# A change to a kernel

A Trainium2 kernel in raw Bass. Each change is traced through the code before it is run; then its result is given, and at the end why.

## The inputs

From the reference program:

~~~python
kernel_name = 'mk_adaln_ffn_d2_seqx_r4_3d198b'
~~~

The reference program's inputs, by name, type and shape:

~~~text
x: float32 [32, 64, 1024]
cond_128: float32 [32, 128]
fside_S_0: float32 [64]
L0_cond_W0: float32 [128, 128]
L0_cond_b0: float32 [128]
L0_cond_W1: float32 [128, 128]
L0_cond_b1: float32 [128]
L0_cond_W2: float32 [128, 8]
L0_cond_b2: float32 [8]
L0_cond_weight: float32 [8, 64, 64, 1]
L0_cond_bias_k: float32 [8, 64]
L0_ffn_weight: float32 [1024, 1024]
L0_ffn_bias: float32 [1024]
L0_ffn_gate_w: float32 [8, 1024]
L0_ffn_in_channel_scale: float32 [8, 1024]
L0_ffn_out_channel_scale: float32 [8, 1024]
L1_cond_weight: float32 [64, 16, 9]
L1_cond_c_weight: float32 [64, 128]
L1_ffn_W: float32 [1024, 1024]
L1_ffn_b: float32 [1024]
L1_ffn_Wq: float32 [256, 1024]
L1_ffn_Wk: float32 [256, 1024]
L1_ffn_A: float32 [8, 16, 1024]
L1_ffn_Bm: float32 [8, 1024, 16]
~~~

## The kernel

This version passes the check below. Parts that the changes do not touch are left out, as marked.

~~~python
from contextlib import ExitStack
import concourse.bass as bass
from concourse import mybir
F32 = mybir.dt.float32
F32R = mybir.dt.float32r
ALU = mybir.AluOpType
ACT = mybir.ActivationFunctionType
AX = mybir.AxisListType
P = 128
B, S, H = 32, 64, 1024
TILES = B * S // P
PAIRS = TILES // 2
L8 = H // P
HALF = 512
E = 8
K8 = 8
R = 16
DK = 32
GROUPS, CG, TAPS = 4, 16, 9
NBG = 2 * GROUPS
NB = P + 1
NQK = 2 * E * DK
NA = E * R
NH = (NQK + NA) // 2
NW = 2 * NH + HALF
EP = 32
C_W0, C_CT, C_B0, C_B1 = 0, 128, 160, 161
C_W1, C_W2, C_CW = 162, 290, 298
C_GATE, C_ID, C_SEL = 362, 618, 746
C_RLO, C_SLO, C_SSG = 754, 755, 756
C_END = 757
PRODUCTS = ((0, 0), (0, 1), (1, 0))
TURN_AT, BLOCK_AT, SUM_AT, CONV0_AT = 7, 18, 26, 4
LORA_AT = 11
R_B2, R_FS, R_BK = 0, 8, 72
R_HALF, R_TILE, R_END = 136, 264, 392
def adaln_ffn_kernel(nc, x, consts, rows, mix, wsign, scales, bias0, toep, tapin, wearly, wlate, bm, bias1, out):
    x1_dram = nc.dram_tensor("x1_scratch", (TILES * P, H), F32, kind="Internal").ap()
    rows_dram = nc.dram_tensor("token_rows_scratch", (2, B, S), F32, kind="Internal").ap()
    aggb_row = rows_dram[0:1].rearrange("a b s -> a (b s)")
    ctx_row = rows_dram[1:2].rearrange("a b s -> a (b s)")
    ctx = ExitStack()
    with ctx:
        def sb(name, shape, dt=F32):
            return ctx.enter_context(nc.sbuf_tensor(name, shape, dt))
        def sem(name):
            return ctx.enter_context(nc.semaphore(name))
        def sems(name):
            return [sem(f"{name}{p}") for p in range(2)]
        cst = sb("cst", [P, C_END])
        rws = sb("rws", [64, R_END])
        late = sb("late", [P, 2 * L8 * HALF], F32R)
        early = sb("early", [P, 2, L8, NW], F32R)
        lora = sb("lora", [P, 2, H], F32R)
# ... lines 55 to 57 left out
        scale_w = sb("scale_w", [P, HALF], F32R)
        parts = sb("parts", [P, 2, 2, L8, P], F32R)
        y_t = sb("y_t", [P, 2, L8, P])
        work = sb("work", [P, 3, H])
        xs = sb("xs", [P, 2, H])
# ... lines 63 to 65 left out
        mixes = sb("mixes", [P, 2, S, K8])
        agg = sb("agg", [P, 2, S])
        att_bc = sb("att_bc", [P, TILES, K8])
        bias_bc = sb("bias_bc", [P, H])
        row_bc = sb("row_bc", [P, 2, P])
        routing = sb("routing", [P, P])
        routing_hi = sb("routing_hi", [P, P], F32R)
        routing_t = sb("routing_t", [P, P], F32R)
        gate = sb("gate", [P, 64])
        logits_t = sb("logits_t", [P, P])
        qk = sb("qk", [P, 2, NQK // 2])
        wh = sb("wh", [P, NA])
        wh_t = sb("wh_t", [P, 2, P], F32R)
        hid = sb("hid", [P, 2, B])
        att = sb("att", [B, 64])
        att_t = sb("att_t", [K8, B])
        tok_rows = sb("tok_rows", [B, 2, S])
        signs = late[:, :].rearrange("p (c n) -> p c n", c=L8)
        wlate_s = late[:, :].rearrange("p (a c n) -> p a c n", a=2, c=L8)
        mix_w, weighted = mixes[:, 0, :, :], mixes[:, 1, :, :]
        z_t = y_t[:, 0, :, :]
        steps_in = xs[:, 1, :].rearrange("p (n q) -> p n q", n=NBG)
        pairs_in = mixes[:, :, :, :].rearrange("p a s k -> p (a s k)").rearrange("p (n q) -> p n q", n=NBG)
# ... lines 89 to 98 left out
        bank = [ctx.enter_context(nc.psum_tensor(f"bank{k}", [P, HALF], F32)) for k in range(8)]
# ... lines 100 to 127 left out
        first_rows_ready = sem("first_rows_ready")
        sign_loaded = [sem(f"sign_loaded{c}") for c in range(L8)]
        signs_ready = sem("signs_ready")
        agg_weighted = sem("agg_weighted")
        agg_ready = sem("agg_ready")
        scale_hi = sem("scale_hi")
        scale_ready = sem("scale_ready")
        y_done = sem("y_done")
        y_biased = sem("y_biased")
        logits_made = sem("logits_made")
        logits_copied = sem("logits_copied")
        logits_done = sem("logits_done")
        gate_max = sem("gate_max")
        gate_exp = sem("gate_exp")
        gate_rcp = sem("gate_rcp")
        routing_ready = sem("routing_ready")
        routing_turned = sem("routing_turned")
        routing_rounded = sem("routing_rounded")
        routing_split = sem("routing_split")
        in_scale_done = sem("in_scale_done")
        out_scale_done = sem("out_scale_done")
        u_ready = sem("u_ready")
        u_hi = sem("u_hi")
        first_scaled = sem("first_scaled")
# ... lines 152 to 192 left out
        def tile_rows(dram, t):
            return dram[bass.ds(t * P, P), :]
        @block.sync
        def _(sp):
            def load_x(i, p):
                sp.dma_start(xs[:, p, :], tile_rows(x, 2 * i + p)).then_inc(x_loaded[p], 16)
            def load_row(row, i, p, loaded):
                src = row[0:1, bass.ds((2 * i + p) * P, P)]
                sp.dma_start(row_bc[:, p, :], src.broadcast_to([P, P])).then_inc(loaded[p], 16)
            def load_stage(p, src, n):
                sp.dma_start(stage[:, p, 0:n], src).then_inc(stage_loaded[p], 16)
            def load_consts(k, lo, hi):
                sp.dma_start(cst[:, lo:hi], consts[:, lo:hi]).then_inc(consts_loaded[k], 16)
            def load_sign(c):
                sp.dma_start(sign_src[c], wsign[:, c, :]).then_inc(sign_loaded[c], 16)
# ... lines 208 to 221 left out
            def load_next(i, p, biased):
                sp.wait_ge(y_biased, biased)
                load_x(i, p)
                load_row(aggb_row, i, p, aggb_loaded)
            def load_again(i, p):
                sp.dma_start(resid[:, p, :], tile_rows(x, 2 * i + p)).then_inc(x_again_loaded[p], 16)
# ... lines 228 to 243 left out
            def store_x1(i, p):
                sp.wait_ge(x1_ready, 4 * i + 2 * p + 2)
                sp.dma_start(tile_rows(x1_dram, 2 * i + p), resid[:, p, :]).then_inc(x1_stored[p], 16)
            def replace_x1(i, p):
                store_x1(i, p)
                sp.wait_ge(x1_stored[p], 16 * (i + 1))
                load_again(i + 1, p)
            def next_chunk(i):
                sp.wait_ge(stage_hi[0], i + 1)
                sp.wait_ge(stage_lo[0], i + 1)
                load_stage(0, wearly[:, bass.ds(i + 1, 1), :].rearrange("p a n -> p (a n)"), NW)
# ... lines 255 to 260 left out
            late_i, last = PAIRS - 3, PAIRS - 1
            def load_raw(i, p, turned=False):
                sp.wait_ge(x1_stored[p], 16 * (i + 1))
                src = tile_rows(x1_dram, 2 * i + p).rearrange("(n c) (l q) -> l c n q", c=CG, l=L8)
# ... lines 265 to 299 left out
            def load_resid(i, p):
                sp.dma_start(resid[:, p, :], tile_rows(x1_dram, 2 * i + p)).then_inc(resid_loaded[p], 16)
# ... lines 302 to 304 left out
            def store_out(i, p, both):
                sp.wait_ge(out_ready, both)
                sp.dma_start(tile_rows(out, 2 * i + p), resid[:, p, :]).then_inc(out_stored[p], 16)
            def replace_out(i, p, first=False):
                both = 4 * i + 2 * p + 2
                sp.wait_ge(z_biased, both)
                if not first:
                    load_raw(i + 1, p)
                    load_raw(i + 1, p, True)
                load_row(ctx_row, i + 1, p, ctx_loaded)
                store_out(i, p, both)
                sp.wait_ge(out_stored[p], 16 * (i + 1))
                load_resid(i + 1, p)
# ... lines 318 to 330 left out
        def _(pe):
            mm = nc.tensor.matmul
            pe.wait_ge(consts_loaded[0], 16)
            mm(bank[0][:, 0:B], cst[:, C_W0:C_W0 + P], cst[:, C_CT:C_CT + B], start=True, stop=True).then_inc(mlp_done, 1)
            pe.wait_ge(consts_loaded[1], 16)
            pe.wait_ge(mlp_act, 1)
            mm(bank[0][:, B:2 * B], cst[:, C_W1:C_W1 + P], hid[:, 0, :], start=True, stop=True).then_inc(mlp_done, 1)
            pe.wait_ge(mlp_act, 2)
            mm(bank[2][0:B, 0:K8], hid[:, 1, :], cst[:, C_W2:C_W2 + K8], start=True, stop=True).then_inc(mlp_done, 1)
            mm(bank[7][0:B, 0:S], cst[:, C_CT:C_CT + B], cst[:, C_CW:C_CW + S], start=True, stop=True).then_inc(ctx_done, 1)
            pe.wait_ge(consts_loaded[2], 16)
            pe.wait_ge(att_tiled, 1)
            mm(bank[2][:, 0:P], rws[0:B, R_HALF:R_HALF + P], wh[0:B, :], start=True, stop=True).then_inc(att_spread, 1)
            pe.wait_ge(att_step, 4)
            nc.tensor.transpose(bank[3][0:K8, 0:B], att[:, 32:32 + K8], ident[0:B, 0:B]).then_inc(att_turned, 1)
            bias_k = rws[0:K8, R_BK:R_BK + S]
            def first_rows(p):
                pe.wait_ge(att_rep_ready, p + 1)
                for b in range(2 * p, 2 * p + 2):
                    last = mm(bank[4 + 2 * p][:, b * S:(b + 1) * S], att_rep[:, b, :], bias_k, start=True, stop=True)
                last.then_inc(first_rows_done, 1)
            first_rows(0)
            pe.wait_ge(att_t_ready, 1)
            mm(bank[5][0:B, 0:S], att_t[:, :], bias_k, start=True, stop=True).then_inc(aggb_done, 1)
            def inputs_of_y(i, p):
                pe.wait_ge(x_loaded[p], 16 * (i + 1))
                pe.wait_ge(agg_ready, 2 * i + p + 1)
            def product_y(i, p, chunks=range(L8)):
                for c in chunks:
                    for b in range(2):
                        for g in range(2):
                            at = c * P + g * S
                            rows = slice(b * S, (b + 1) * S)
                            made = mm(bank[b][g * S:(g + 1) * S, c * S:(c + 1) * S], xs[rows, p, at:at + S],
                                      agg[rows, p, :], start=True, stop=True)
                        if c == L8 - 1:
                            made.then_inc(y_done, 1)
            def product_logits(i, p, first_tile=False):
                pe.wait_ge(y_biased, 4 * i + 2 * p + 2)
                if not first_tile:
                    pe.wait_ge(gate_exp, 2 * i + p)
                for c in range(L8):
                    at = slice(EP * (c % 4), EP * (c % 4) + EP)
                    made = mm(bank[2][at, 0:P], cst[:, C_GATE + c * EP:C_GATE + (c + 1) * EP], y_t[:, p, c, :],
                              start=(c < 4), stop=(c >= 4))
                made.then_inc(logits_made, 1)
            def sum_logits(i, p, first_tile=False):
                pe.wait_ge(logits_copied, 2 * i + p + 1)
                if not first_tile:
                    pe.wait_ge(u_ready, 4 * i + 2 * p - 1)
                mm(bank[2][:, 0:E], logits_t[:, :], cst[:, C_SEL:C_SEL + E], start=True, stop=True).then_inc(logits_done, 1)
            def turn_routing(i, p, first_tile=False):
                pe.wait_ge(routing_ready, 2 * i + p + 1)
                if not first_tile:
                    pe.wait_ge(u_ready, 4 * i + 2 * p)
                nc.tensor.transpose(bank[3][:, 0:P], routing[:, :], ident).then_inc(routing_turned, 1)
            def product_scales(i, p, first_tile=False, copied=1):
                pe.wait_ge(routing_split, 2 * i + p + 1)
                pe.wait_ge(logits_copied, 2 * i + p + copied)
                if not first_tile:
                    pe.wait_ge(out_scale_ready, 4 * i + 2 * p)
                def out_scale(c):
                    rows = slice(64 + 32 * c, 96 + 32 * c)
                    mm(bank[6 + c][:, :], routing_t[rows, :], scale_w[rows, :], start=True,
                       stop=True).then_inc(out_scale_done, 1)
                for c in range(4):
                    for h in range(2):
                        rows = slice(32 * h, 32 * h + 32)
                        made = mm(bank[2 + h][:, c * P:(c + 1) * P], scale_w[rows, c * P:(c + 1) * P],
                                  routing_t[rows, :], start=True, stop=True)
                        if c == 3:
                            made.then_inc(in_scale_done, 1)
                    if c < 2 and not first_tile:
                        out_scale(c)
                if first_tile:
                    for c in range(2):
                        out_scale(c)
            def ffn0_step(i, p, k, first_tile=False):
                h, c, a = k // 16, k % 16 // 8 * 4 + k % 4, k % 8 // 4
                if k in (0, 8) and first_tile:
                    pe.wait_ge(first_hi, 1 + k // 8)
                if k in ((2, 10) if first_tile else (0, 8)):
                    pe.wait_ge(u_hi, 4 * i + 2 * p + 1 + k // 8)
                if k in (4, 12):
                    pe.wait_ge(u_lo, 4 * i + 2 * p + 1 + k // 8)
                if k % 16 == 0 and not first_tile:
                    pe.wait_ge(scaled, 4 * i + 2 * p - 1 + h)
                if first_tile and h == 0 and a == 0:
                    pe.wait_ge(signs_ready, c + 1)
                last = mm(bank[4 + h][:, :], parts[:, p, a, c, :], signs[:, c, h * HALF:(h + 1) * HALF],
                          start=(k % 16 == 0), stop=(k % 16 == 15))
                if k % 16 == 15:
                    last.then_inc(ffn0_done, 1)
            inputs_of_y(0, 0)
            product_y(0, 0)
            first_rows(1)
            product_logits(0, 0, True)
            sum_logits(0, 0, True)
            inputs_of_y(0, 1)
            product_y(0, 1, range(4))
            turn_routing(0, 0, True)
            pe.wait_ge(scale_ready, 1)
            product_scales(0, 0, True)
            product_y(0, 1, range(4, L8))
            def period0(i, p, one, two=None, three=None):
                for k in range(32):
                    if k == TURN_AT:
                        turn_routing(*one)
                    if k == BLOCK_AT:
                        if three:
                            inputs_of_y(*three)
                        if two:
                            product_logits(*two)
                        if three:
                            product_y(*three)
                        product_scales(*one, copied=2 if two else 1)
                    if k == SUM_AT and two:
                        sum_logits(*two)
                    ffn0_step(i, p, k)
            for k in range(32):
                if k == 6:
                    pe.wait_ge(u_ready, 1)
                    product_logits(0, 1)
                if k == 10:
                    inputs_of_y(1, 0)
                    sum_logits(0, 1)
                    product_y(1, 0)
                if k == 16:
                    turn_routing(0, 1)
                if k == 22:
                    inputs_of_y(1, 1)
                    product_logits(1, 0)
                    product_y(1, 1)
                    product_scales(0, 1, copied=2)
                if k == 28:
                    sum_logits(1, 0)
                ffn0_step(0, 0, k, True)
            period0(0, 1, (1, 0), (1, 1), (2, 0))
            with pe.Fori(1, PAIRS - 2) as i:
                period0(i, 0, (i, 1), (i + 1, 0), (i + 1, 1))
                period0(i, 1, (i + 1, 0), (i + 1, 1), (i + 2, 0))
            last_i = PAIRS - 1
            period0(last_i - 1, 0, (last_i - 1, 1), (last_i, 0), (last_i, 1))
            period0(last_i - 1, 1, (last_i, 0), (last_i, 1))
            period0(last_i, 0, (last_i, 1))
            def inputs_of_conv(i, p):
                pe.wait_ge(raw_loaded[p], (i + 1) * (16 * L8))
            def product_conv(p, other):
                low, high = slice(0, S), slice(S, P)
                steps = ((low, 1, slice(0, P)), (high, 0, slice(0, P)), (low, 0, low), (high, 1, high))
                for n in range(NBG):
                    for k, (rows, s, cols) in enumerate(steps):
                        into = (bank[n // 4], bank[other + n // 4])[k % 2]
                        at = (n % 4) * P
                        for g in range(2):
                            last = mm(into[g * S:(g + 1) * S, at + cols.start:at + cols.stop],
# ... lines 487 to 490 left out
            def inputs_of_filter(i, p):
                pe.wait_ge(conv_in_ready, 6 * i + 3 * p - 3)
            def product_filter(other):
                into = ((bank[0], bank[1]), (bank[other], bank[other + 1]))
                for n in range(NBG):
                    for a, src in enumerate((steps_in, pairs_in)):
                        for r in range(2):
                            rows = slice(r * S, (r + 1) * S)
                            for g in range(2):
                                last = mm(into[a][r][g * S:(g + 1) * S, n * S:(n + 1) * S],
                                          src[rows, n, g * S:(g + 1) * S], taps[rows, a, n % 4, :], start=True, stop=True)
                            if n == NBG - 1 and a == 1:
                                last.then_inc(conv_done, 1)
            for k in range(32):
                if k == CONV0_AT:
                    pe.wait_ge(y_biased, 2 * TILES)
                    pe.wait_ge(band_loaded, 16)
                    pe.wait_ge(pads_zeroed, 2)
                    pe.wait_ge(u_ready, 2 * TILES)
                    inputs_of_conv(0, 0)
                    product_conv(0, 2)
                ffn0_step(last_i, 1, k)
            def z_step(dst, w, p, k, close=True):
                c, (a, b) = k // 3, PRODUCTS[k % 3]
                return mm(dst, parts[:, p, a, c, :], w(b, c), start=(k == 0), stop=(close and k == 23))
            def period1(i, p, ni, q, late_ready=None):
                pe.wait_ge(z_hi, 4 * i + 2 * p + 2)
                pe.wait_ge(z_lo, 4 * i + 2 * p + 2)
# ... lines 519 to 547 left out
                def add_lora(h):
                    for k, (a, b) in enumerate(PRODUCTS):
                        last = mm(o[h][:, :], wh_t[:, a, :], lora[:, b, h * HALF:(h + 1) * HALF],
                                  start=False, stop=(k == 2))
                    last.then_inc(ffn1_done, 1)
# ... lines 553 to 563 left out
            pe.wait_ge(z_biased, 2)
            pe.wait_ge(u_ready, 2 * TILES)
            pe.wait_ge(taps_made, 5)
            period1(0, 0, 0, 1, True)
            def gates(i, p):
                pe.wait_ge(qk_mult, 2 * i + p)
                pe.wait_ge(z_biased, 4 * i + 2 * p + 2)
# ... lines 571 to 584 left out
        def _(act):
# ... lines 586 to 588 left out
            for k in range(2):
                act.wait_ge(mlp_done, k + 1)
                do(hid[:, k, :], bank[0][:, k * B:(k + 1) * B], ACT.Gelu,
                   bias=cst[:, C_B0 + k:C_B0 + k + 1]).then_inc(mlp_act, 1)
            act.wait_ge(att_step, 2)
            do(att[:, 16:16 + K8], att[:, 0:K8], ACT.Exp, bias=att[:, 8:9], accum_out=att[:, 9:10]).then_inc(att_exp, 1)
            act.wait_ge(att_turned, 1)
            def repeat_first(p):
                pair = bank[3][0:K8, 2 * p:2 * p + 2].rearrange("k (b a) -> k b a", a=1)
                do(att_rep[:, 2 * p:2 * p + 2, :], pair.broadcast_to([K8, 2, P]), ACT.Copy).then_inc(att_rep_ready, 1)
            def copy_first(p):
                act.wait_ge(first_rows_done, p + 1)
                do(row_bc[:, p, :], bank[4 + 2 * p][:, p * P:(p + 1) * P], ACT.Copy).then_inc(first_rows_ready, 1)
            repeat_first(0)
            do(att_t[:, :], bank[3][0:K8, 0:B], ACT.Copy).then_inc(att_t_ready, 1)
            repeat_first(1)
            copy_first(0)
            def take_signs(c):
                act.wait_ge(sign_loaded[c], 16)
                do(signs[:, c, :], sign_src[c], ACT.Sign).then_inc(signs_ready, 1)
            for c in range(2):
                take_signs(c)
            act.wait_ge(scales_loaded, 16)
            do(scale_w[:, :], bias_bc[:, 0:HALF], ACT.Copy, scale=cst[:, C_SSG:C_SSG + 1]).then_inc(scale_hi, 1)
            copy_first(1)
            take_signs(2)
            def copy_logits(i, p):
                act.wait_ge(logits_made, 2 * i + p + 1)
                do(logits_t[:, :], bank[2][:, 0:P], ACT.Copy).then_inc(logits_copied, 1)
            def gate_exps(i, p):
                act.wait_ge(gate_max, 2 * i + p + 1)
                do(gate[:, 8:16], bank[2][:, 0:E], ACT.Exp, bias=gate[:, 0:1], accum_out=gate[:, 1:2]).then_inc(gate_exp, 1)
            def spread_routing(i, p):
                act.wait_ge(gate_rcp, 2 * i + p + 1)
                do(routing[:, :].rearrange("p (a e) -> p a e", e=E),
                   gate[:, 8:16].rearrange("p (a e) -> p a e", a=1).broadcast_to([P, P // E, E]), ACT.Copy,
                   scale=gate[:, 4:5]).then_inc(routing_ready, 1)
            def round_routing(i, p):
                act.wait_ge(routing_turned, 2 * i + p + 1)
                do(routing_hi[:, :], bank[3][:, 0:P], ACT.Copy).then_inc(routing_rounded, 1)
            def round_parts(i, p, src, ready, done, cols, halves=(0, 1)):
                for h in halves:
                    act.wait_ge(ready, 4 * i + 2 * p + h + 1)
                    do(cols(parts[:, p, 0], h), cols(src, h), ACT.Copy).then_inc(done, 1)
            by_block = lambda a, h: a[:, 4 * h:4 * h + 4, :]
            by_token = lambda a, h: a[:, :, 64 * h:64 * h + 64]
            def copy_out_scale(i, p, h, reused=True):
                act.wait_ge(out_scale_done, 4 * i + 2 * p + h + 1)
                if reused:
                    act.wait_ge(x1_ready, 4 * i + 2 * p - 1 + h)
                do(os_sb[:, h * HALF:(h + 1) * HALF], bank[6 + h][:, :], ACT.Copy).then_inc(out_scale_ready, 1)
            def round_stage(p, n, loaded, dst):
                act.wait_ge(stage_loaded[p], loaded)
                do(dst, stage[:, p, 0:n], ACT.Copy).then_inc(stage_hi[p], 1)
            def round_u(i, p, fresh=False):
                if not fresh:
                    act.wait_ge(ffn0_done, 4 * i + 2 * p - 2)
                round_parts(i, p, y_t[:, p], u_ready, u_hi, by_block)
            copy_logits(0, 0)
            gate_exps(0, 0)
            spread_routing(0, 0)
            round_routing(0, 0)
            take_signs(3)
            take_signs(4)
            act.wait_ge(signs_ready, 5)
            for h in range(2):
                act.wait_ge(first_scaled, h + 1)
                do(parts[:, 0, 0, 4 * h:4 * h + 2, :], y_t[:, 0, 4 * h:4 * h + 2, :], ACT.Copy).then_inc(first_hi, 1)
                act.wait_ge(u_ready, h + 1)
                do(parts[:, 0, 0, 4 * h + 2:4 * h + 4, :], y_t[:, 0, 4 * h + 2:4 * h + 4, :], ACT.Copy).then_inc(u_hi, 1)
            for c in range(5, L8):
                take_signs(c)
            copy_out_scale(0, 0, 0, False)
            copy_out_scale(0, 0, 1, False)
            copy_logits(0, 1)
            gate_exps(0, 1)
            spread_routing(0, 1)
            act.wait_ge(signs_ready, L8)
            round_routing(0, 1)
            copy_logits(1, 0)
            round_u(0, 1, True)
            gate_exps(1, 0)
            spread_routing(1, 0)
            copy_out_scale(0, 1, 0)
            round_stage(1, H, 16, lora[:, 0, :])
            def period0(i, p, one, two=None, chunk=None):
                if one:
                    round_routing(*one)
                copy_out_scale(i, p, 1)
                if chunk is not None:
                    round_stage(0, NW, (chunk + 1) * 16, early[:, 0, bass.ds(chunk, 1), :].rearrange("p a n -> p (a n)"))
                if two:
                    copy_logits(*two)
                if one:
                    round_u(*one)
                if two:
                    gate_exps(*two)
                    spread_routing(*two)
                if one:
                    copy_out_scale(*one, 0)
            period0(0, 1, (1, 0), (1, 1), 0)
            with act.Fori(1, PAIRS - 1) as i:
# ... lines 691 to 695 left out
            round_parts(0, 0, z_t, z_biased, z_hi, by_token)
            period0(last, 1, None, None, last)
            act.wait_ge(ffn0_done, 2 * TILES)
            for k in range(4):
                act.wait_ge(late_loaded[k], 16)
                do(wlate_s[:, 0, 2 * k:2 * k + 2, :].rearrange("p c n -> p (c n)"), late_src[k],
                   ACT.Copy).then_inc(late_hi, 1)
            def period1(i, p, ni, q, cols=by_block):
                nq, n0 = NQK // 2, NH - NQK // 2
                act.wait_ge(qk_done, 4 * i + 2 * p + 1)
                do(qk[:, 0, 0:n0], bank[2][:, nq:NH], ACT.Copy).then_inc(k_copied, 1)
                act.wait_ge(qk_done, 4 * i + 2 * p + 2)
                do(qk[:, 0, n0:nq], bank[3][:, 0:nq - n0], ACT.Copy).then_inc(k_copied, 1)
                act.wait_ge(score_max, 4 * i + 2 * p + 2)
                do(gate[:, 16:24], gate[:, 24:32], ACT.Exp, bias=gate[:, 2:3], scale=float(DK) ** -0.5,
                   accum_out=gate[:, 3:4]).then_inc(score_exp, 1)
                if ni is not None:
                    round_parts(ni, q, z_t, z_biased, z_hi, cols, (0,))
                act.wait_ge(wh_turned, 2 * i + p + 1)
                do(wh_t[:, 0, :], bank[3][:, NH:NH + P], ACT.Copy).then_inc(wh_hi, 1)
                if ni is not None:
                    round_parts(ni, q, z_t, z_biased, z_hi, cols, (1,))
# ... lines 718 to 726 left out
        def _(dve):
# ... lines 728 to 733 left out
            dve.wait_ge(att_step, 1)
            v.tensor_reduce(att[:, 8:9], att[:, 0:K8], AX.X, ALU.max, negate=True).then_inc(att_step, 1)
            dve.wait_ge(att_exp, 1)
            v.reciprocal(att[:, 10:11], att[:, 9:10]).then_inc(att_step, 1)
            dve.wait_ge(att_step, 3)
            v.scalar_tensor_tensor(att_tiles, att[:, 16:16 + K8].rearrange("b (t k) -> b t k", t=1).broadcast_to([B, TILES, K8]),
                                   att[:, 10:11], rws[0:B, R_TILE:R_TILE + P].rearrange("b (t k) -> b t k", t=TILES),
                                   ALU.mult, ALU.mult).then_inc(att_tiled, 1)
            v.tensor_scalar(att[:, 32:32 + K8], att[:, 16:16 + K8], att[:, 10:11], None, ALU.mult).then_inc(att_step, 1)
            dve.wait_ge(att_spread, 1)
            v.tensor_copy(att_bc[:, :, :].rearrange("p t k -> p (t k)"), bank[2][:, 0:P]).then_inc(att_bc_ready, 1)
            def mix_kernels(i, p, first_tile=False):
                t = 2 * i + p
                if not first_tile:
                    dve.wait_ge(agg_ready, t)
                v.tensor_tensor(weighted[:, :, :], mix_w[:, :, :], att_bc[:, bass.ds(t, 1), :].broadcast_to([P, S, K8]),
                                ALU.mult).then_inc(agg_weighted, 1)
                dve.wait_ge(agg_weighted, t + 1)
                v.tensor_reduce(agg[:, p, :], weighted[:, :, :], AX.X, ALU.add).then_inc(agg_ready, 1)
            dve.wait_ge(mix_loaded, 16)
            dve.wait_ge(att_bc_ready, 1)
# ... lines 755 to 759 left out
            v.tensor_copy(tok_rows[:, 0, :], bank[5][0:B, 0:S]).then_inc(tok_rows_ready, 1)
            def add_mix_bias(i, p, first_tiles=False):
                if first_tiles:
                    dve.wait_ge(first_rows_ready, p + 1)
                else:
                    dve.wait_ge(aggb_loaded[p], 16 * i)
                    dve.wait_ge(u_lo, 4 * i + 2 * p - 2)
                for b in range(2):
                    dve.wait_ge(y_done, 4 * i + 2 * p + b + 1)
                    tokens = slice(b * S, (b + 1) * S)
                    v.tensor_tensor(y_t[:, p, :, tokens], bank[b][:, :].rearrange("p (c t) -> p c t", c=L8),
                                    row_bc[:, p:p + 1, tokens].broadcast_to([P, L8, S]), ALU.add).then_inc(y_biased, 1)
            def route_max(i, p):
                dve.wait_ge(logits_done, 2 * i + p + 1)
                v.tensor_reduce(gate[:, 0:1], bank[2][:, 0:E], AX.X, ALU.max, negate=True).then_inc(gate_max, 1)
            def route_sum(i, p):
                dve.wait_ge(gate_exp, 2 * i + p + 1)
                v.reciprocal(gate[:, 4:5], gate[:, 1:2]).then_inc(gate_rcp, 1)
            def split_routing(i, p):
                dve.wait_ge(routing_rounded, 2 * i + p + 1)
                v.scalar_tensor_tensor(routing_t[:, :], routing_hi[:, :].bitcast(F32), cst[:, C_RLO:C_RLO + 1],
                                       bank[3][:, 0:P], ALU.mult, ALU.add).then_inc(routing_split, 1)
            def scale_in(i, p):
                for h in range(2):
                    dve.wait_ge(in_scale_done, 4 * i + 2 * p + h + 1)
                    y_h = y_t[:, p, 4 * h:4 * h + 4, :]
                    v.tensor_tensor(y_h, bank[2 + h][:, :].rearrange("p (c t) -> p c t", c=4), y_h,
                                    ALU.mult).then_inc(u_ready, 1)
            def take_rest(i, p, src, rounded, done, cols, halves=(0, 1)):
                for h in halves:
                    dve.wait_ge(rounded, 4 * i + 2 * p + h + 1)
                    v.tensor_tensor(cols(parts[:, p, 1], h), cols(src, h), cols(parts[:, p, 0], h).bitcast(F32),
                                    ALU.subtract).then_inc(done, 1)
            def scale_out(i, p, h):
                dve.wait_ge(ffn0_done, 4 * i + 2 * p + h + 1)
                dve.wait_ge(out_scale_ready, 4 * i + 2 * p + h + 1)
                o = os_sb[:, h * HALF:(h + 1) * HALF]
                v.tensor_tensor(o, bank[4 + h][:, :], o, ALU.mult).then_inc(scaled, 1)
            by_block = lambda a, h: a[:, 4 * h:4 * h + 4, :]
            by_token = lambda a, h: a[:, :, 64 * h:64 * h + 64]
            def rest_of_u(i, p, h):
                take_rest(i, p, y_t[:, p], u_hi, u_lo, by_block, (h,))
            add_mix_bias(0, 0, True)
            dve.wait_ge(scale_hi, 1)
            v.scalar_tensor_tensor(scale_w[:, :], bias_bc[:, 0:HALF], cst[:, C_SLO:C_SLO + 1], scale_w[:, :].bitcast(F32),
                                   ALU.mult, ALU.add).then_inc(scale_ready, 1)
            route_max(0, 0)
            route_sum(0, 0)
            split_routing(0, 0)
            for h in range(2):
                dve.wait_ge(in_scale_done, h + 1)
                for c, done in ((4 * h, first_scaled), (4 * h + 2, u_ready)):
                    y_q = y_t[:, 0, c:c + 2, :]
                    made = bank[2 + h][:, :].rearrange("p (c t) -> p c t", c=4)[:, c - 4 * h:c - 4 * h + 2, :]
                    v.tensor_tensor(y_q, made, y_q, ALU.mult).then_inc(done, 1)
            rest_of_u(0, 0, 0)
            add_mix_bias(0, 1, True)
            rest_of_u(0, 0, 1)
            mix_kernels(1, 0)
            route_max(0, 1)
            route_sum(0, 1)
            mix_kernels(1, 1)
            add_mix_bias(1, 0)
            split_routing(0, 1)
            scale_out(0, 0, 0)
            scale_in(0, 1)
            rest_of_u(0, 1, 0)
            route_max(1, 0)
            rest_of_u(0, 1, 1)
            route_sum(1, 0)
            add_mix_bias(1, 1)
            mix_kernels(2, 0)
            def period0(i, p, before, one, two=None, three=None, four=None):
                scale_out(*before, 1)
                split_routing(*one)
                if four:
                    mix_kernels(*four)
                scale_out(i, p, 0)
                scale_in(*one)
                rest_of_u(*one, 0)
                if two:
                    route_max(*two)
                rest_of_u(*one, 1)
                if two:
                    route_sum(*two)
                if three:
                    add_mix_bias(*three)
            period0(0, 1, (0, 0), (1, 0), (1, 1), (2, 0), (2, 1))
            dve.wait_ge(taps_loaded, 16)
            low, high = slice(0, S), slice(S, P)
            v.tensor_copy(taps[:, 0], tap_block[0]).then_inc(taps_made, 1)
            v.tensor_tensor(taps[:, 1], tap_block[1], tap_block[3], ALU.add).then_inc(taps_made, 1)
# ... lines 852 to 854 left out
            dve.wait_ge(taps_made, 4)
            v.tensor_scalar(taps[:, 1], taps[:, 1], 0.5, None, ALU.mult).then_inc(taps_made, 1)
            with dve.Fori(1, PAIRS - 2) as i:
                period0(i, 0, (i - 1, 1), (i, 1), (i + 1, 0), (i + 1, 1), (i + 2, 0))
# ... lines 859 to 897 left out
            def rest_of_late(k):
                dve.wait_ge(late_hi, k + 1)
                cols = slice(2 * k, 2 * k + 2)
                hi, lo = (wlate_s[:, a, cols, :].rearrange("p c n -> p (c n)") for a in range(2))
                v.tensor_tensor(lo, late_src[k], hi.bitcast(F32), ALU.subtract).then_inc(late_lo, 1)
            rest_of_late(1)
            rest_of_late(3)
            def period1(i, p, ni, q, first=False):
                t1 = 2 * i + p + 1
                dve.wait_ge(k_copied, 2 * t1)
# ... lines 908 to 911 left out
                dve.wait_ge(scores_ready, t1)
                v.tensor_reduce(gate[:, 5:6], gate[:, 24:32], AX.X, ALU.max, negate=True).then_inc(score_max, 1)
                dve.wait_ge(score_max, 2 * t1 - 1)
                v.tensor_scalar(gate[:, 2:3], gate[:, 5:6], float(DK) ** -0.5, None, ALU.mult).then_inc(score_max, 1)
                dve.wait_ge(score_exp, t1)
                v.reciprocal(gate[:, 6:7], gate[:, 3:4]).then_inc(score_rcp, 1)
                dve.wait_ge(score_rcp, t1)
                w = gate[:, 16:24].rearrange("p (e a) -> p e a", a=1).broadcast_to([P, E, R])
# ... lines 920 to 948 left out
        def _(pool):
            g = nc.gpsimd
            def add_bias0(i, p):
                pool.wait_ge(x_again_loaded[p], 16 * (i + 1))
                g.tensor_tensor(resid[:, p, :], resid[:, p, :], bias_bc[:, :], ALU.add).then_inc(xb_ready, 2)
            def make_x1(i, p, h):
                pool.wait_ge(xb_ready, 4 * i + 2 * p + 2)
                pool.wait_ge(scaled, 4 * i + 2 * p + h + 1)
                cols = slice(h * HALF, (h + 1) * HALF)
                g.tensor_tensor(resid[:, p, cols], os_sb[:, cols], resid[:, p, cols], ALU.add).then_inc(x1_ready, 1)
            def rest_of_stage(p, n, rounded, dst, hi):
                pool.wait_ge(stage_hi[p], rounded)
                g.tensor_tensor(dst, stage[:, p, 0:n], hi.bitcast(F32), ALU.subtract).then_inc(stage_lo[p], 1)
            def split_chunk(chunk):
                hi, lo = (early[:, a, bass.ds(chunk, 1), :].rearrange("p a n -> p (a n)") for a in range(2))
                rest_of_stage(0, NW, chunk + 1, lo, hi)
            def period0(before, now, chunk=None):
                make_x1(*before, 1)
                add_bias0(*now)
                if chunk is not None:
                    split_chunk(chunk)
                make_x1(*now, 0)
# ... lines 971 to 992 left out
            def add_bias1(i, p):
                pool.wait_ge(resid_loaded[p], 16 * (i + 1))
                g.tensor_tensor(resid[:, p, :], resid[:, p, :], bias_bc[:, :], ALU.add).then_inc(resid_ready, 1)
            def filter_inputs(i, p, first=False):
                if not first:
                    pool.wait_ge(conv_done, 4 * i + 2 * p + 4)
                pool.wait_ge(raw_loaded[p], i * (32 * L8) + 16 * L8)
                low, high, done = slice(0, S), slice(S, P), 6 * i + 3 * p - 6
                g.tensor_tensor(steps_in, raw[:, p, :, 0:P], raw[:, p, :, 1:NB], ALU.subtract).then_inc(conv_in_ready, 1)
                pool.wait_ge(conv_in_ready, done + 1)
                g.tensor_tensor(pairs_in[low], raw[low, p, :, 1:NB], raw_turned[low, p], ALU.add).then_inc(conv_in_ready, 1)
                pool.wait_ge(conv_in_ready, done + 2)
                g.tensor_tensor(pairs_in[high], raw_turned[high, p], raw[high, p, :, 0:P], ALU.subtract).then_inc(conv_in_ready, 1)
                pool.wait_ge(conv_in_ready, done + 3)
# ... lines 1007 to 1016 left out
_INS = ["x", "consts", "rows", "mix", "wsign", "scales", "bias0", "toep", "tapin", "wearly", "wlate", "bm", "bias1"]
def lay_out(a):
    import numpy as np
    f = {k: np.asarray(v) for k, v in a.items()}
    z = lambda *s: np.zeros(s, np.float32)
    perm = lambda w, axis: np.moveaxis(np.moveaxis(w, axis, -1).reshape(*np.moveaxis(w, axis, -1).shape[:-1], P, L8)
                                       .swapaxes(-1, -2).reshape(np.moveaxis(w, axis, -1).shape), -1, axis)
    turned = lambda w: w.reshape(w.shape[0], P, L8).transpose(1, 2, 0)
    consts = z(P, C_END)
    consts[:, C_W0:C_W0 + P] = f["L0_cond_W0"]
    consts[:, C_W1:C_W1 + P] = f["L0_cond_W1"]
    consts[:, C_W2:C_W2 + K8] = f["L0_cond_W2"]
    consts[:, C_CW:C_CW + S] = f["L1_cond_c_weight"].T
    consts[:, C_CT:C_CT + B] = f["cond_128"].T
    consts[:, C_B0] = f["L0_cond_b0"]
    consts[:, C_B1] = f["L0_cond_b1"]
    consts[:, C_GATE:C_ID].reshape(P, L8, EP)[:, :, 0:E] = turned(f["L0_ffn_gate_w"])
    consts[:, C_SEL:C_SEL + E] = np.arange(P)[:, None] % EP == np.arange(E)[None]
    consts[:, C_ID:C_ID + P] = np.eye(P, dtype=np.float32)
    rows = z(64, R_END)
    rows[0:B, R_B2:R_B2 + K8] = f["L0_cond_b2"]
    rows[0:B, R_FS:R_FS + S] = f["fside_S_0"]
    rows[0:K8, R_BK:R_BK + S] = f["L0_cond_bias_k"]
    consts[:, C_RLO] = -((np.arange(P) // (2 * E)) % 2)
    consts[:, C_SLO] = (np.arange(P) // E) % 2
    consts[:, C_SSG] = 1 - 2 * consts[:, C_SLO]
    batch = np.arange(B)[:, None]
    rows[0:B, R_HALF:R_HALF + P] = batch % 2 == np.arange(P)[None] // S
    rows[0:B, R_TILE:R_TILE + P] = batch // 2 == np.arange(P)[None] // K8
    mix = np.tile(f["L0_cond_weight"].reshape(K8, S, S).transpose(2, 1, 0), (2, 1, 1))
    scales = np.concatenate([np.tile(perm(f[name], 1)[:, h * HALF:(h + 1) * HALF], (4, 1))
                             for name in ("L0_ffn_in_channel_scale", "L0_ffn_out_channel_scale") for h in range(2)])
    wsign = turned(perm(f["L0_ffn_weight"], 0))
    cw = f["L1_cond_weight"].reshape(GROUPS, CG, CG, TAPS)
    toep = z(2, L8, CG, GROUPS, L8, CG)
    for l in range(L8):
        for k in range(TAPS):
            m = l + k
            toep[m // L8, m % L8, :, :, l, :] = cw[:, :, :, k].transpose(2, 0, 1)
    block = [toep[j // 2, 4 * (j % 2):4 * (j % 2) + 4, :, :, 0:4, :].reshape(S, GROUPS * S) for j in range(3)]
    tapin = np.concatenate([np.concatenate([block[0], block[2]])] + [np.tile(b, (2, 1)) for b in block], axis=1)
# ... lines 1058 to 1065 left out
def kernel(**inputs):
# ... lines 1067 to 1072 left out
    for name in _INS:
        a = np.ascontiguousarray(given[name])
        arrays[f"in_{name}"] = a
        args.append(nc.dram_tensor(f"in_{name}", a.shape, mybir.dt.from_np(a.dtype), kind="ExternalInput").ap())
    out = nc.dram_tensor("out_tokens", (TILES * P, H), F32, kind="ExternalOutput").ap()
# ... lines 1078 to 1082 left out
~~~

## The check

Each version is built for the chip and then run in the instruction-level simulator with its race detector on. The run must end, and the outputs must be finite and agree with the reference within bounds. A version can fail by a data race, a semaphore race, a deadlock, NaN or inf, wrong values, a read of memory that it has not written, or a refusal by the build. The simulator fills memory that was never written with NaN and refuses most reads of bytes that still belong to an earlier tile.

## Change 1, to the kernel above

~~~diff
--- before.py
+++ after.py
@@ -26,11 +26,11 @@
 EP = 32
 C_W0, C_CT, C_B0, C_B1 = 0, 128, 160, 161
 C_W1, C_W2, C_CW = 162, 290, 298
-C_GATE, C_ID, C_SEL = 362, 618, 746
-C_RLO, C_SLO, C_SSG = 754, 755, 756
-C_END = 757
+C_GATE, C_ID = 362, 618
+C_RLO, C_SLO, C_SSG = 746, 747, 748
+C_END = 749
 PRODUCTS = ((0, 0), (0, 1), (1, 0))
-TURN_AT, BLOCK_AT, SUM_AT, CONV0_AT = 7, 18, 26, 4
+BLOCK_AT, CONV0_AT = 18, 4
 LORA_AT = 11
 R_B2, R_FS, R_BK = 0, 8, 72
 R_HALF, R_TILE, R_END = 136, 264, 392
@@ -72,7 +72,7 @@
         routing_hi = sb("routing_hi", [P, P], F32R)
         routing_t = sb("routing_t", [P, P], F32R)
         gate = sb("gate", [P, 64])
-        logits_t = sb("logits_t", [P, P])
+        logits = sb("logits", [P, EP])
         qk = sb("qk", [P, 2, NQK // 2])
         wh = sb("wh", [P, NA])
         wh_t = sb("wh_t", [P, 2, P], F32R)
@@ -135,8 +135,7 @@
         y_done = sem("y_done")
         y_biased = sem("y_biased")
         logits_made = sem("logits_made")
-        logits_copied = sem("logits_copied")
-        logits_done = sem("logits_done")
+        logits_turned = sem("logits_turned")
         gate_max = sem("gate_max")
         gate_exp = sem("gate_exp")
         gate_rcp = sem("gate_rcp")
@@ -368,25 +367,21 @@
             def product_logits(i, p, first_tile=False):
                 pe.wait_ge(y_biased, 4 * i + 2 * p + 2)
                 if not first_tile:
-                    pe.wait_ge(gate_exp, 2 * i + p)
+                    pe.wait_ge(u_ready, 4 * i + 2 * p - 1)
                 for c in range(L8):
-                    at = slice(EP * (c % 4), EP * (c % 4) + EP)
-                    made = mm(bank[2][at, 0:P], cst[:, C_GATE + c * EP:C_GATE + (c + 1) * EP], y_t[:, p, c, :],
-                              start=(c < 4), stop=(c >= 4))
+                    for t in range(P // EP):
+                        tokens = slice(EP * t, EP * t + EP)
+                        made = mm(bank[2][tokens, 0:EP], cst[:, C_GATE + c * EP:C_GATE + (c + 1) * EP], y_t[:, p, c, tokens],
+                                  start=(c == 0), stop=(c == L8 - 1))
                 made.then_inc(logits_made, 1)
-            def sum_logits(i, p, first_tile=False):
-                pe.wait_ge(logits_copied, 2 * i + p + 1)
-                if not first_tile:
-                    pe.wait_ge(u_ready, 4 * i + 2 * p - 1)
-                mm(bank[2][:, 0:E], logits_t[:, :], cst[:, C_SEL:C_SEL + E], start=True, stop=True).then_inc(logits_done, 1)
             def turn_routing(i, p, first_tile=False):
                 pe.wait_ge(routing_ready, 2 * i + p + 1)
                 if not first_tile:
                     pe.wait_ge(u_ready, 4 * i + 2 * p)
                 nc.tensor.transpose(bank[3][:, 0:P], routing[:, :], ident).then_inc(routing_turned, 1)
-            def product_scales(i, p, first_tile=False, copied=1):
+            def product_scales(i, p, first_tile=False, turned=1):
                 pe.wait_ge(routing_split, 2 * i + p + 1)
-                pe.wait_ge(logits_copied, 2 * i + p + copied)
+                pe.wait_ge(logits_turned, 2 * i + p + turned)
                 if not first_tile:
                     pe.wait_ge(out_scale_ready, 4 * i + 2 * p)
                 def out_scale(c):
@@ -425,7 +420,6 @@
             product_y(0, 0)
             first_rows(1)
             product_logits(0, 0, True)
-            sum_logits(0, 0, True)
             inputs_of_y(0, 1)
             product_y(0, 1, range(4))
             turn_routing(0, 0, True)
@@ -434,18 +428,15 @@
             product_y(0, 1, range(4, L8))
             def period0(i, p, one, two=None, three=None):
                 for k in range(32):
-                    if k == TURN_AT:
-                        turn_routing(*one)
                     if k == BLOCK_AT:
                         if three:
                             inputs_of_y(*three)
+                        turn_routing(*one)
                         if two:
                             product_logits(*two)
                         if three:
                             product_y(*three)
-                        product_scales(*one, copied=2 if two else 1)
-                    if k == SUM_AT and two:
-                        sum_logits(*two)
+                        product_scales(*one, turned=2 if two else 1)
                     ffn0_step(i, p, k)
             for k in range(32):
                 if k == 6:
@@ -453,7 +444,6 @@
                     product_logits(0, 1)
                 if k == 10:
                     inputs_of_y(1, 0)
-                    sum_logits(0, 1)
                     product_y(1, 0)
                 if k == 16:
                     turn_routing(0, 1)
@@ -461,9 +451,7 @@
                     inputs_of_y(1, 1)
                     product_logits(1, 0)
                     product_y(1, 1)
-                    product_scales(0, 1, copied=2)
-                if k == 28:
-                    sum_logits(1, 0)
+                    product_scales(0, 1, turned=2)
                 ffn0_step(0, 0, k, True)
             period0(0, 1, (1, 0), (1, 1), (2, 0))
             with pe.Fori(1, PAIRS - 2) as i:
@@ -612,12 +600,9 @@
             do(scale_w[:, :], bias_bc[:, 0:HALF], ACT.Copy, scale=cst[:, C_SSG:C_SSG + 1]).then_inc(scale_hi, 1)
             copy_first(1)
             take_signs(2)
-            def copy_logits(i, p):
-                act.wait_ge(logits_made, 2 * i + p + 1)
-                do(logits_t[:, :], bank[2][:, 0:P], ACT.Copy).then_inc(logits_copied, 1)
             def gate_exps(i, p):
                 act.wait_ge(gate_max, 2 * i + p + 1)
-                do(gate[:, 8:16], bank[2][:, 0:E], ACT.Exp, bias=gate[:, 0:1], accum_out=gate[:, 1:2]).then_inc(gate_exp, 1)
+                do(gate[:, 8:16], logits[:, 0:E], ACT.Exp, bias=gate[:, 0:1], accum_out=gate[:, 1:2]).then_inc(gate_exp, 1)
             def spread_routing(i, p):
                 act.wait_ge(gate_rcp, 2 * i + p + 1)
                 do(routing[:, :].rearrange("p (a e) -> p a e", e=E),
@@ -644,7 +629,6 @@
                 if not fresh:
                     act.wait_ge(ffn0_done, 4 * i + 2 * p - 2)
                 round_parts(i, p, y_t[:, p], u_ready, u_hi, by_block)
-            copy_logits(0, 0)
             gate_exps(0, 0)
             spread_routing(0, 0)
             round_routing(0, 0)
@@ -660,25 +644,21 @@
                 take_signs(c)
             copy_out_scale(0, 0, 0, False)
             copy_out_scale(0, 0, 1, False)
-            copy_logits(0, 1)
             gate_exps(0, 1)
             spread_routing(0, 1)
             act.wait_ge(signs_ready, L8)
             round_routing(0, 1)
-            copy_logits(1, 0)
             round_u(0, 1, True)
             gate_exps(1, 0)
             spread_routing(1, 0)
             copy_out_scale(0, 1, 0)
             round_stage(1, H, 16, lora[:, 0, :])
             def period0(i, p, one, two=None, chunk=None):
+                copy_out_scale(i, p, 1)
                 if one:
                     round_routing(*one)
-                copy_out_scale(i, p, 1)
                 if chunk is not None:
                     round_stage(0, NW, (chunk + 1) * 16, early[:, 0, bass.ds(chunk, 1), :].rearrange("p a n -> p (a n)"))
-                if two:
-                    copy_logits(*two)
                 if one:
                     round_u(*one)
                 if two:
@@ -769,9 +749,14 @@
                     tokens = slice(b * S, (b + 1) * S)
                     v.tensor_tensor(y_t[:, p, :, tokens], bank[b][:, :].rearrange("p (c t) -> p c t", c=L8),
                                     row_bc[:, p:p + 1, tokens].broadcast_to([P, L8, S]), ALU.add).then_inc(y_biased, 1)
+            def turn_logits(i, p, first_tile=False):
+                dve.wait_ge(logits_made, 2 * i + p + 1)
+                if not first_tile:
+                    dve.wait_ge(gate_exp, 2 * i + p)
+                v.transpose(logits[:, :], bank[2][:, 0:EP]).then_inc(logits_turned, 1)
             def route_max(i, p):
-                dve.wait_ge(logits_done, 2 * i + p + 1)
-                v.tensor_reduce(gate[:, 0:1], bank[2][:, 0:E], AX.X, ALU.max, negate=True).then_inc(gate_max, 1)
+                dve.wait_ge(logits_turned, 2 * i + p + 1)
+                v.tensor_reduce(gate[:, 0:1], logits[:, 0:E], AX.X, ALU.max, negate=True).then_inc(gate_max, 1)
             def route_sum(i, p):
                 dve.wait_ge(gate_exp, 2 * i + p + 1)
                 v.reciprocal(gate[:, 4:5], gate[:, 1:2]).then_inc(gate_rcp, 1)
@@ -803,6 +788,7 @@
             dve.wait_ge(scale_hi, 1)
             v.scalar_tensor_tensor(scale_w[:, :], bias_bc[:, 0:HALF], cst[:, C_SLO:C_SLO + 1], scale_w[:, :].bitcast(F32),
                                    ALU.mult, ALU.add).then_inc(scale_ready, 1)
+            turn_logits(0, 0, True)
             route_max(0, 0)
             route_sum(0, 0)
             split_routing(0, 0)
@@ -816,11 +802,13 @@
             add_mix_bias(0, 1, True)
             rest_of_u(0, 0, 1)
             mix_kernels(1, 0)
+            turn_logits(0, 1)
             route_max(0, 1)
             route_sum(0, 1)
             mix_kernels(1, 1)
             add_mix_bias(1, 0)
             split_routing(0, 1)
+            turn_logits(1, 0)
             scale_out(0, 0, 0)
             scale_in(0, 1)
             rest_of_u(0, 1, 0)
@@ -831,9 +819,11 @@
             mix_kernels(2, 0)
             def period0(i, p, before, one, two=None, three=None, four=None):
                 scale_out(*before, 1)
-                split_routing(*one)
                 if four:
                     mix_kernels(*four)
+                split_routing(*one)
+                if two:
+                    turn_logits(*two)
                 scale_out(i, p, 0)
                 scale_in(*one)
                 rest_of_u(*one, 0)
@@ -1031,7 +1021,6 @@
     consts[:, C_B0] = f["L0_cond_b0"]
     consts[:, C_B1] = f["L0_cond_b1"]
     consts[:, C_GATE:C_ID].reshape(P, L8, EP)[:, :, 0:E] = turned(f["L0_ffn_gate_w"])
-    consts[:, C_SEL:C_SEL + E] = np.arange(P)[:, None] % EP == np.arange(E)[None]
     consts[:, C_ID:C_ID + P] = np.eye(P, dtype=np.float32)
     rows = z(64, R_END)
     rows[0:B, R_B2:R_B2 + K8] = f["L0_cond_b2"]
~~~

### Trace

Step 1. Hunks in order.
- Constants: `C_SEL` is removed; `C_RLO, C_SLO, C_SSG` become 746, 747, 748; `C_END` becomes 749; `TURN_AT` and `SUM_AT` go.
- SBUF: `logits_t` [P, 128] becomes `logits` [P, 32].
- Semaphores: `logits_copied` and `logits_done` are replaced by `logits_turned`.
- PE `product_logits`: the wait moves from `gate_exp` to `u_ready`; 32 matmuls go into four 32-partition quadrants of `bank[2][:, 0:32]`. `sum_logits` is removed. `product_scales` waits on `logits_turned`.
- PE order: `sum_logits` calls are dropped everywhere; in `period0`, `turn_routing` moves to BLOCK_AT, ahead of `product_logits`.
- ACT: `copy_logits` is removed, `gate_exps` reads `logits`, and `copy_out_scale` moves ahead of `round_routing`.
- DVE: `turn_logits` is new, `route_max` reads `logits`, and `split_routing` moves after `mix_kernels`.
- `lay_out`: the selector constant is removed.

Step 2. Constant columns. `C_ID` is 618, the identity takes 128 columns and ends at 746, and RLO, SLO and SSG sit at 746 to 748, below 749. No overlap. The printed users go by name. The ranges given to `load_consts` are in left-out lines and are not judged. SBUF shrinks, so space is no question.

Step 3. Is the new logits layout right? The stationary operand is [128, 32] gate columns and the moving operand is `y_t[:, p, c, tokens]`, [128, 32], so the output is [32 experts (8 real), 32 tokens] at partitions 32t. `v.transpose(logits[:, :], bank[2][:, 0:EP])` turns each 32x32 block independently, as the Trainium skill's VectorE page describes. Partition 32t+j of `logits` then holds token 32t+j, with experts along the columns. `logits[:, 0:E]` holds the eight logits of each token. The values and shapes fit; the source is fp32 PSUM and the destination fp32 SBUF.

Step 4. Do the start flags clear one another? Each t writes its own quadrant, with `start=(c == 0)` once per quadrant. The Trainium skill's PSUM page gives the zero region as bank x quadrants written, so four groups open at once in separate quadrants stay independent. All 128 array rows are used, so these are column tiles of one row span. This closes.

Step 5. Tile (0,0). `product_logits(0, 0, True)` waits `y_biased` 2 and has no `u_ready` wait. After it, `logits_made` is 1. DVE `turn_logits(0, 0, True)` brings `logits_turned` to 1, `route_max` brings `gate_max` to 1, ACT `gate_exps` brings `gate_exp` to 1, and the routing follows. `product_scales(0, 0, True)` waits `logits_turned >= 0+0+1`, met. It makes `in_scale_done` 2. DVE's first-tile loop increments `u_ready` once per h, through the pair `(4 * h + 2, u_ready)`. `u_ready` ends at 2.

Step 6. Tile (0,1), k == 6. `pe.wait_ge(u_ready, 1)`, and inside the helper `4 * 0 + 2 * 1 - 1` = 1. Met by tile (0,0), h=0, after both reads of bank 2: `first_scaled` comes first on the same queue and then `u_ready`. `logits_made` becomes 2. At k == 10, `product_y(1, 0)` runs with `agg_ready` 3 from `mix_kernels(1, 0)`. DVE `turn_logits(0, 1)` waits `logits_made` 2 and `gate_exp` 1, so the overwrite of `logits` follows ACT's read. `logits_turned` is 2. `gate_exp` reaches 2 and `routing_ready` 2. At k == 16, `turn_routing(0, 1)` waits `u_ready` 2, met.

Step 7. k == 22 is next on PE: `inputs_of_y(1, 1)`, `product_logits(1, 0)`, `product_y(1, 1)`, `product_scales(0, 1, turned=2)`. `agg_ready` 4 comes from `mix_kernels(1, 1)`, which DVE reaches. In `product_logits(1, 0)` the first wait is `y_biased` 4+0+2 = 6. DVE `add_mix_bias(1, 0)` needs `u_lo` 2 (`rest_of_u(0, 0, 0)` and `(0, 0, 1)`) and `y_done` 5 and 6 from `product_y(1, 0)`; both are met and `y_biased` reaches 6.
The new wait is `pe.wait_ge(u_ready, 4 * i + 2 * p - 1)` = 4+0-1 = 3. Who makes the third `u_ready`?

Step 8. The writers of `u_ready` in print are the first-tile loop (values 1 and 2) and `scale_in`. The third increment is `scale_in(0, 1)`, h=0, which begins with `dve.wait_ge(in_scale_done, 4 * 0 + 2 + 0 + 1)` = 3. `in_scale_done` stands at 2 after tile (0,0). Its third increment comes from `product_scales(0, 1, turned=2)`, which PE issues after `product_logits(1, 0)` in the same k == 22 block. PE's wait therefore stands in front of the matmuls that would satisfy it.

Step 9. Can a left-out line supply an extra `u_ready`? The final consumers wait `pe.wait_ge(u_ready, 2 * TILES)`, exactly two per tile, and `turn_routing` uses `4 * i + 2 * p` for all earlier tiles complete. The printed increments give exactly that rate. An additional increment would break those counts, so none is indicated.

Step 10. The DVE side confirms a second arm. `turn_logits(1, 0)` is placed before `scale_out(0, 0, 0)` and `scale_in(0, 1)`, and waits `logits_made >= 3`, which only `product_logits(1, 0)` provides. Even if DVE passed it, `scale_in` would still lack `in_scale_done` 3. ACT has passed `round_routing(0, 1)` and stops in `round_u(0, 1, True)` at `u_ready` 3. PE, DVE and ACT all stand still.

Step 11. Was this order safe before? The old `product_logits` waited only on `gate_exp` 2i+p, which does not depend on `product_scales` of the preceding tile. The `u_ready` threshold `4 * i + 2 * p - 1` belonged to `sum_logits`, called at k == 28, after `product_scales(0, 1)`. The threshold moved with its formula into a call that precedes the scales.

Step 12. The steady state has the same shape. `period0(0, 1, (1, 0), (1, 1), (2, 0))`: `product_logits(1, 1)` waits `u_ready` 5, which is `scale_in(1, 0)`, h=0, fed by the later `product_scales(1, 0)`. The loop's middle trips repeat it; the last call with `two=None` alone is free of it.

Step 13. Could a race be met earlier? Bank 2 up to the stall: the att spread copy is read by DVE before `y_biased` 2; logits (0,0) are read under `logits_made`; scales (0,0) are written after `logits_turned` 1; logits (0,1) are written after `u_ready` 1. ACT no longer reads bank 2 for logits. Bank 3: `turn_routing(0, 1)` follows `u_ready` 2. `routing_hi` is rewritten after `routing_turned` 2, and PE's turn of (0,1) waits `u_ready` 2, which is past `split_routing(0, 0)`. No unordered pair appears before k == 22.

Step 14. Weighing. The layout, flags and transpose hold, and no build refusal shows. The circular wait at k == 22 of the first FFN block is certain on every schedule: PE waits `u_ready` 3, DVE waits `logits_made` 3, and `in_scale_done` 3 lies behind PE's own wait. The forecast is a deadlock.

Verdict before the run: it deadlocks (chance of passing: 3 in 100).

### Result

The version deadlocked.

~~~text
DeadlockException: Deadlock detected!
simulate(): machine quiescent with 46 timeline(s) still parked — deadlock:
  core 0 I-2701: parked on SemWait { wait: SyncWait { sync_type: semaphore, id: 164, ant_name: Some("u_ready"), wait_mode: sem_ge_imm, wait_value: Some(3), wait_reg: None }, receive_overhead_ns: 8 }
  core 0 I-3029: parked on SemWait { wait: SyncWait { sync_type: semaphore, id: 153, ant_name: Some("logits_made"), wait_mode: sem_ge_imm, wait_value: Some(3), wait_reg: None }, receive_overhead_ns: 11 }
  core 0 I-3593: parked on SemWait { wait: SyncWait { sync_type: semaphore, id: 171, ant_name: Some("scaled"), wait_mode: sem_ge_imm, wait_value: Some(1), wait_reg: None }, receive_overhead_ns: 35 }
  core 0 I-3783: parked on SemWait { wait: SyncWait { sync_type: semaphore, id: 152, ant_name: Some("y_biased"), wait_mode: sem_ge_reg, wait_value: None, wait_reg: Some("SP_tmp_97") }, receive_overhead_ns: 0 }
  core 0 I-726: parked on SemWait { wait: SyncWait { sync_type: semaphore, id: 164, ant_name: Some("u_ready"), wait_mode: sem_ge_imm, wait_value: Some(3), wait_reg: None }, receive_overhead_ns: 29 }
[cut]
~~~

## Trying a fix

Steps 7, 8 and 10 found it: I-2701 is the wait for `u_ready` 3 in `product_logits(1, 0)`, and I-3029 is the wait for `logits_made` 3 in `turn_logits(1, 0)`. The repair needs only the read of the previous logits, `logits_turned` at `2 * i + p`; `turn_routing` covers older scales.

~~~diff
--- before.py
+++ after.py
@@ -368,5 +368,5 @@
                 pe.wait_ge(y_biased, 4 * i + 2 * p + 2)
                 if not first_tile:
-                    pe.wait_ge(u_ready, 4 * i + 2 * p - 1)
+                    pe.wait_ge(logits_turned, 2 * i + p)
                 for c in range(L8):
                     for t in range(P // EP):
~~~

For (1, 0) the wait becomes `logits_turned` 2, already made, so `product_scales(0, 1)` can follow. The same line mends every `period0`. Bank 2 still holds scales two tiles old; `turn_routing`, issued first, waits for both of their reads, and tile (0, 1) has the explicit `u_ready` 1. The remaining risks are the unseen last periods, SP ordering in left-out lines, and output values that the deadlock hid. Chance of passing: 87 in 100.

The patched version passed the check.

The pass confirms that without the cycle every wait is met; the patched version was not run on a chip. The patch cures the fault and gives up nothing: `turn_routing` or the earlier `product_scales` already holds the new threshold.

"I-2701 is the wait for `u_ready` 3 in `product_logits(1, 0)`" is likely false: two lines wait for that value, PE's in `product_logits(1, 0)` and ACT's in `round_u(0, 1, True)`. The printed waits with immediate values seem to be numbered in the order of the engine blocks, so I-726 is likely PE's and I-2701 ACT's.

## Why change 1 failed

A wait must not name an increment that depends on work queued behind it on the same engine. The change broke this rule by giving `product_logits` the threshold of `sum_logits`, which was called after the previous tile's `product_scales`. Until then the second wait in `product_logits` was for `gate_exp` at `2 * i + p`.

A chip would hang too (not run): the code gives a wait that nothing can satisfy, and the Trainium skill's page on debugging hangs lists unsatisfiable semaphore waits as a cause.

The trace in hindsight. The forecast was right, by the right cause. Steps 7 and 8 decided it, and step 10 foresaw the DVE wait and the second wait on `u_ready`.

Step 11 is false where it says the old `product_logits` "waited only on `gate_exp` 2i+p": it also waited `y_biased` for 4i+2p+2. The conclusion stands, since from tile (1, 0) on neither wait depends on the scales of the tile before.

Step 9 argued about left-out lines from the counts of other waits; the result settles that nothing there supplied the third increment in time. Step 12's steady-state cycle follows from the code, but the failing run stopped before reaching it. The pass of the patched version agrees with steps 3 and 4 on the layout and the flags.

To carry over. When a wait moves from one call into another that is issued earlier on the same engine, recompute its threshold for the first trip and for the steady state, and check that the increment it names does not depend on work queued behind the wait.
